# A change to a kernel

A Trainium2 kernel in raw Bass. Each change is traced through the code before it is run; then its result is given, and at the end why.

## The inputs

From the reference program:

~~~python
kernel_name = 'mk_decoder_postln_d1_seqx_r8_a6f1b9'
~~~

The reference program's inputs, by name, type and shape:

~~~text
x: float32 [4, 256, 512]
ctx_4096: float32 [4, 64, 512]
mask_1x1xSxS2_ff0: float32 [1, 1, 256, 64]
L0_attn_qkv_w: float32 [512, 1536]
L0_attn_qkv_b: float32 [1536]
L0_attn_out_w: float32 [512, 512]
L0_attn_out_b: float32 [512]
L0_xattn_q_proj_w: float32 [4096, 512]
L0_xattn_k_proj_w: float32 [1024, 512]
L0_xattn_v_proj_w: float32 [1024, 512]
L0_xattn_o_proj_w: float32 [512, 4096]
L0_xattn_q_norm_w: float32 [128]
L0_xattn_k_norm_w: float32 [128]
L0_ffn_gate_w: float32 [8, 512]
L0_ffn_base_w: float32 [512, 512]
L0_ffn_base_b: float32 [512]
L0_ffn_lora_A: float32 [8, 16, 512]
L0_ffn_lora_B: float32 [8, 512, 16]
~~~

## The kernel

This version passes the check below. Parts that the changes do not touch are left out, as marked.

~~~python
from contextlib import ExitStack
import concourse.bass as bass
from concourse import mybir
ALU = mybir.AluOpType
ACT = mybir.ActivationFunctionType
AX = mybir.AxisListType
F32 = mybir.dt.float32
F32R = mybir.dt.float32r
BF16 = mybir.dt.bfloat16
P = 128
B, SEQ, E = 4, 256, 512
NT = B * SEQ // P
KC = E // P
H, D = 32, 16
HQ = H // 4
NI = B * HQ
XH, XG, XD, XS = 32, 8, 128, 64
XR = XH // XG
NE, R = 8, 16
KS = 3 * D + 5
# ... lines 21 to 26 left out
def decoder_layer(nc, xT, x, ctxT, mask, wqkv, qkvb, wout, outb, wqT, wkT, wvT, woT, qn, kn,
                  gateT, baseT, baseb, loraAT, loraB, rope, ident, causal, order, out):
    with ExitStack() as ctx:
        base_at = 16512
        def at(name, kb, shape, dt):
            return nc.alloc_sbuf_tensor_at(name, shape, dt, offset=base_at + int(kb * KB))
        def sem(name):
            return ctx.enter_context(nc.semaphore(name))
        ps = ctx.enter_context(nc.psum_tensor("ps", [P, 8, 512], F32))
# ... lines 36 to 42 left out
        ropes = at("ropes", c0 + 1.5, [P, 2, 2, D], F32)
# ... lines 44 to 46 left out
        wkn = at("wkn", c0 + 1.875, [P, 1], F32)
        wqk = at("wqk", c0 + 1.9375, [P, 1], F32)
        small = at("small", c0 + 2, [P, 256], F32)
        junk = at("junk", 207, [P, P], F32)
        ones = at("ones", 207.5, [P, 32], F32)
        ctxraw = at("ctxraw", 20, [P, KC, B * XS], F32)
        knat = at("knat", 24, [P, 4, 512], F32)
        causf = at("causf", 32, [P, P], F32)
        kvraw = at("kvraw", 110, [P, 4, KC, 512], F32)
        wraw = at("wraw", 142, [P, 3, KC, 512], F32)
        ctxs = at("ctxs", 166, [P, 2, KC, B * XS], F32R)
        kvs = at("kvs", 174, [P, 2, 2, KC, 512], F32R)
        vx = at("vx", 20, [P, NI, 2, 4, D], F32)
        ws = at("ws", 36, [P, 2, 3, KC, 512], F32R)
        qraw = at("qraw", 84, [P, 2, 512], F32)
        qrot = at("qrot", 88, [P, 2, 512], F32)
        qlast = at("qlast", 98, [P, 2, 512], F32)
        qkvbs = at("qkvbs", 92, [P, 3, 512], F32)
        xraw = at("xraw", 98, [P, 2, KC, P], F32)
        xs = at("xs", 102, [P, 2, 2, KC, P], F32R)
        stk = at("stk", 110, [P, 2, 2, 4, 4, SEQ], F32R)
        cpt = at("cpt", 174, [P, 2, 4, 4, SEQ], F32R)
# ... lines 69 to 74 stand in the diff
        aT = at("aT", 80, [P, 2, 2, KC, P], F32R)
        attc = at("attc", 190, [P, 2, E], F32)
        x1c = at("x1c", 104, [P, 2, E], F32)
        ro = at("ro", 203, [P, 2, E], F32)
        xres = at("xres", 194, [P, 2, E], F32)
        outbs = at("outbs", 199, [P, E], F32)
        basebs = at("basebs", 139, [P, E], F32)
        yacc = at("yacc", 24, [P, NT, E], F32)
        x1T = at("x1T", 40, [P, 2, KC, B * SEQ], F32R)
        wqs = at("wqs", 72, [P, XR, 2, KC, P], F32R)
        wxs = at("wxs", 88, [P, XR, 2, E], F32R)
        vwa = at("vwa", 104, [P, 2, 2, 2, E], F32R)
        vwb = at("vwb", 191, [P, 2, 2, 2, E], F32R)
        pT = at("pT", 120, [P, 2, 2, 8, P], F32R)
        vsp = at("vsp", 136, [P, 2, B * XS], F32R)
        nrow = at("nrow", 138, [P, SEQ], F32)
        sT = at("sT", 20, [P, 2, SEQ], F32)
        keyc = at("keyc", 22, [P, B * XS], F32)
        qT = at("qT", 142, [P, 2, B * SEQ], F32)
        sq = at("sq", 150, [P, 2, B * SEQ], F32)
        wqraw = at("wqraw", 158, [P, XR, KC, P], F32)
        wxraw = at("wxraw", 166, [P, XR, E], F32)
# ... lines 97 to 103 left out
        x2T = at("x2T", 40, [P, 2, KC, B * SEQ], F32R)
        lowm = at("lowm", 191, [P, NT, P], F32)
        lowT = at("lowT", 195, [P, NT, P], F32)
        fo = at("fo", 160, [P, 2, E], F32)
        fout = at("fout", 164, [P, 2, E], F32)
        gl = at("gl", 168, [P, NT, NE + P], F32)
        route = at("route", 173, [P, 8, NT, NE], F32)
        wts = at("wts", 175, [P, 8, NT], F32)
        d_const, d_ctx, d_wo, d_f, d_crow, d_bias = map(
            sem, ("d_const", "d_ctx", "d_wo", "d_f", "d_crow", "d_bias"))
        d_stk = [sem(f"d_stk{b}") for b in range(B)]
        d_out = [sem(f"d_out{n}") for n in range(2)]
        d_kv = [sem(f"d_kv{n}") for n in range(4)]
        d_w = [sem(f"d_w{n}") for n in range(3)]
        d_x = [sem(f"d_x{n}") for n in range(2)]
        d_xres = [sem(f"d_xres{n}") for n in range(2)]
        d_wq = [sem(f"d_wq{n}") for n in range(XR)]
        d_wx = [sem(f"d_wx{n}") for n in range(XR)]
        consts_ready, dve_consts = sem("consts_ready"), sem("dve_consts")
        ctx_hi, ctx_lo, kv_hi, kv_lo = map(sem, ("ctx_hi", "ctx_lo", "kv_hi", "kv_lo"))
        k_mm, k_sq, k_ms, k_r, k_nat, k_tr, k_done = map(
            sem, ("k_mm", "k_sq", "k_ms", "k_r", "k_nat", "k_tr", "k_done"))
# ... lines 126 to 132 stand in the diff
            sem, ("v_ready", "pv", "ot_sb", "ob_mm", "o_rec", "o_norm"))
        wo_hi, wo_lo, a_copy, a_tr, a_hi, a_lo, o_mm, o_res, o_sum = map(
            sem, ("wo_hi", "wo_lo", "a_copy", "a_tr", "a_hi", "a_lo", "o_mm", "o_res", "o_sum"))
        o_stat, o_ve, o_rstd, x1_done, x1_tr, x1_hi, x1_free, y_init = map(
            sem, ("o_stat", "o_ve", "o_rstd", "x1_done", "x1_tr", "x1_hi", "x1_free", "y_init"))
        wq_hi, wq_lo, wx_hi, wx_lo = map(sem, ("wq_hi", "wq_lo", "wx_hi", "wx_lo"))
        q_mm, q_free, n_mm, n_row, n_tr, sx_mm = map(sem, ("q_mm", "q_free", "n_mm", "n_row", "n_tr", "sx_mm"))
        st_sb, st_tr, key_sb = sem("st_sb"), sem("st_tr"), sem("key_sb")
        n_sb, n_r, p_scaled, p_masked, p_max, p_sub, p_exp, p_sum, p_rec, p_norm = map(
            sem, ("n_sb", "n_r", "p_scaled", "p_masked", "p_max", "p_sub", "p_exp", "p_sum", "p_rec", "p_norm"))
        xt_mm, xt_hi, xt_lo, z_hi, z_lo = map(sem, ("xt_mm", "xt_hi", "xt_lo", "z_hi", "z_lo"))
        vw_mm, vw_hi, vw_free, y_mm, y_add = map(sem, ("vw_mm", "vw_hi", "vw_free", "y_mm", "y_add"))
        b_hi, b_lo, f_stat, f_ve, f_rstd, f_x2, f_tr, f_hi, f_lo, f_bias = map(
            sem, ("b_hi", "b_lo", "f_stat", "f_ve", "f_rstd", "f_x2", "f_tr", "f_hi", "f_lo", "f_bias"))
        g_mm, g_sb, r_step, r_exp = map(sem, ("g_mm", "g_sb", "r_step", "r_exp"))
        l_low, l_tr, l_sb, l_mm, h_sum, h_stat, h_ve, h_rstd, h_out = map(
            sem, ("l_low", "l_tr", "l_sb", "l_mm", "h_sum", "h_stat", "h_ve", "h_rstd", "h_out"))
        dve_passed, pool_passed = sem("dve_passed"), sem("pool_passed")
        NCONST = 8
        NSTK = 24 * 16
        def over(ap, n):
            return ap.unsqueeze(len(ap.shape)).broadcast_to([*ap.shape, n])
        def heads(ap, n):
            return ap.rearrange("p (a b) -> p a b", a=n)
        def place(i):
            return 1 - i // HQ % 2, i % HQ // 2, 2 * (i % 2)
        def stack(i, par, a, hp):
            slot, chunk, first = place(i)
            return stk[64 * par:64 * par + KS, slot, a, first + hp, chunk, :]
        def shift_rows(i, par):
            slot, chunk, first = place(i)
            return stk[64 * par + 2 * D:64 * par + 2 * D + 4, slot, 0, first:first + 2, chunk, :]
# ... lines 165 to 171 stand in the diff
        def rotated(t):
            return qlast if t == NT - 1 else qrot
        def top_of(i, c):
            return small[:, 112 + 8 * (i % 2) + 4 * c:116 + 8 * (i % 2) + 4 * c]
        def vws(b):
            return (vwa, vwb)[b // 2][:, b % 2]
        def f_bank(t):
            return (t + NT // 2) % NT if isinstance(t, int) else t - NT // 2
        def y_bank(c):
            return (7, 4)[c]
        block = ctx.enter_context(nc.Block())
        @block.sync
        def _(sp):
            sp.dma_start(ctxraw[:], ctxT).then_inc(d_ctx, 16)
            for n in range(4):
                sp.dma_start(kvraw[:, n], (wkT, wvT)[n // 2][n % 2]).then_inc(d_kv[n], 16)
                if n == 3:
                    for dst, src in ((identf[:], ident), (maskx[:], mask.rearrange("(c p) k -> p c k", p=P)),
                                     (qkvbs[:].rearrange("p a b -> p (a b)"), qkvb.partition_broadcast(P)),
                                     (ropes[:], rope), (wqn[:], qn), (wkn[:], kn),
                                     (orders[:], order.partition_broadcast(P)), (causf[:], causal)):
                        sp.dma_start(dst, src).then_inc(d_const, 16)
# ... lines 194 to 199 left out
            def x_load(t):
                sp.wait_ge(x_lo, t - 1)
                sp.wait_ge(x_hi, t - 1)
                sp.dma_start(xraw[:, t % 2], xT[t]).then_inc(d_x[t % 2], 16)
            def stack_rows(b, par, hp, group):
                rows = slice(D * (2 * hp + par), D * (2 * hp + par + 1))
                row = 64 * par + (0, D, 2 * D + 5)[group]
                pieces = (slice(0, 4, 2), slice(0, 4, 3), slice(1, 3))[group]
                sp.dma_start(stk[row:row + D, 1 - b % 2, :, hp, :, :].bitcast(F32).rearrange("p a c k -> p a (c k)"),
                             cpt[rows, b % 2, pieces, :, :].bitcast(F32).rearrange("p a c k -> p a (c k)")
                             ).then_inc(d_stk[b], 16)
# ... lines 211 to 218 left out
            def const_rows(slot):
                for par in range(2):
                    own = slice(64 * par + 2 * D, 64 * par + 2 * D + 5)
                    for half in range(1 - slot, 2):
                        sp.dma_start(stk[own, slot, :, 2 * half:2 * half + 2].bitcast(F32)
                                     .rearrange("p a h c k -> p a (h c k)"),
                                     stk[own, 0, :, 0:2].bitcast(F32).rearrange("p a h c k -> p a (h c k)")
# ... lines 226 to 231 left out
            sp.wait_ge(crow_done, 6)
# ... lines 233 to 239 left out
            sp.wait_ge(qk_hi, 4)
            sp.wait_ge(qk_lo, 4)
            stack_batch(0, between)
            sp.wait_ge(qk_hi, 8)
            sp.wait_ge(qk_lo, 8)
# ... lines 245 to 247 left out
            for b in range(2, B):
                sp.wait_ge(qk_hi, 4 * b + 4)
                sp.wait_ge(qk_lo, 4 * b + 4)
                sp.wait_ge(t_mm, 4 * HQ * (b - 1))
                stack_batch(b)
            sp.wait_ge(d_stk[3], NSTK)
# ... lines 254 to 298 left out
        def _(pool):
            def minus(hi, lo, raw):
                return nc.gpsimd.tensor_tensor(lo, raw, hi.bitcast(F32), ALU.subtract)
# ... lines 302 to 306 left out
            minus(ctxs[:, 0], ctxs[:, 1], ctxraw[:]).then_inc(ctx_lo, 1)
# ... lines 308 to 310 left out
            minus(kvs[:, 1, 0], kvs[:, 1, 1], kvraw[:, 1]).then_inc(kv_lo, 1)
# ... lines 312 to 315 left out
            def w_low(n):
                pool.wait_ge(d_w[n], 16)
                pool.wait_ge(w_hi, n + 1)
                minus(ws[:, 0, n], ws[:, 1, n], wraw[:, n]).then_inc(w_lo, 1)
            w_low(0)
            for s in range(2):
                pool.wait_ge(d_x[s], 16)
                pool.wait_ge(x_hi, s + 1)
                minus(xs[:, s, 0], xs[:, s, 1], xraw[:, s]).then_inc(x_lo, 1)
            pool.wait_ge(w_lo, 2)
            w_low(2)
            for t in range(2, NT):
                pool.wait_ge(d_x[t % 2], 16 * (t // 2) + 16)
                pool.wait_ge(x_hi, t + 1)
                minus(xs[:, t % 2, 0], xs[:, t % 2, 1], xraw[:, t % 2]).then_inc(x_lo, 1)
            pool.wait_ge(qkv_mm, 3 * NT)
            nc.gpsimd.memset(vst[:], 1.0).then_inc(v_ready, 1)
            pool.wait_ge(v_ready, 1)
            pool.wait_ge(qkv_free, 3 * NT + 6)
            def v_copy(i):
                if 3 <= i < NI // 2 + 3:
                    pool.wait_ge(m_zero, 2 * (i - 2))
                if i >= 2:
                    pool.wait_ge(pv, i - 1)
                nc.gpsimd.tensor_copy(vst[:, i % 2, :, :, 0:D], vx[:, i]).then_inc(v_ready, 1)
            def clear_shift(i):
                pool.wait_ge(t_mm, 4 * i + 4)
                pool.wait_ge(v_ready, i + 4)
                for par in range(2):
# ... lines 345 to 352 stand in the diff
                pool.wait_ge(wq_hi, h + 1)
                minus(wqs[:, j, 0], wqs[:, j, 1], wqraw[:, j]).then_inc(wq_lo, 1)
            pool.wait_ge(wo_hi, 1)
            minus(wos[:, 0], wos[:, 1], woraw[:]).then_inc(wo_lo, 1)
            wq_low(0, 0)
            wq_low(1, 1)
            pool.wait_ge(d_bias, 16)
            with pool.Fori(0, NT // 2) as u:
                for s in range(2):
                    pool.wait_ge(d_xres[s], 16 * u + 16)
                    nc.gpsimd.tensor_tensor(xres[:, s], xres[:, s], outbs[:], ALU.add).then_inc(o_res, 1)
                    pool.wait_ge(o_ve, 2 * u + s + 1)
                    nc.gpsimd.tensor_tensor(small[:, 64 + s:65 + s], small[:, 62 + s:63 + s], mhalf[:, 0:1],
                                            ALU.pow).then_inc(o_rstd, 1)
            def prob_of(j):
                return prob[:, j // 2, :, j % 2, :]
            def query_rms(h):
                pool.wait_ge(n_sb, h + 1)
                nc.gpsimd.tensor_tensor(small[:, 80:88], small[:, 72:80], mhalf[:], ALU.pow).then_inc(n_r, 1)
            def add_mask(h, j):
                p = prob_of(j)
                m = maskx[:].unsqueeze(1).broadcast_to([P, B, 2, XS])
# ... lines 375 to 385 left out
            def wx_low(h, j):
                pool.wait_ge(wx_hi, h + 1)
                minus(wxs[:, j, 0], wxs[:, j, 1], wxraw[:, j]).then_inc(wx_lo, 1)
# ... lines 389 to 395 left out
            def attend(g, more):
# ... lines 397 to 420 left out
                minus(vsp[:, 0], vsp[:, 1], VTx[:, g]).then_inc(z_lo, 1)
# ... lines 422 to 432 left out
            minus(gas[:, 0], gas[:, 1], garaw[:]).then_inc(b_lo, 1)
# ... lines 434 to 443 left out
            minus(bases[:, 0], bases[:, 1], baseraw[:]).then_inc(b_lo, 1)
# ... lines 445 to 453 left out
        def _(act):
            def copy(dst, src):
                return nc.scalar.activation(dst, src, ACT.Copy)
# ... lines 457 to 465 left out
            for u in range(4):
                act.wait_ge(k_tr, u + 1)
                n, t = u // 2, u % 2
                nc.scalar.activation(KTx[:, 4 * n:4 * n + 4, t * P:(t + 1) * P], heads(ps[:, 4 + u % 2, :], 4),
                                     ACT.Copy, scale=wqk[:, 0:1]).then_inc(k_done, 1)
            def qk_high(t, a):
                if t >= 4 and a == 0:
                    act.wait_ge(d_stk[t // 2 - 2], NSTK)
                act.wait_ge(qk_tr, 2 * t + a + 1)
                copy(compact(t, 2 * a), heads(ps[:, turned_bank(t, a), :], 4)).then_inc(qk_hi, 1)
            def x_high(t):
                act.wait_ge(d_x[t % 2], 16 * (t // 2) + 16)
                act.wait_ge(qkv_mm, 3 * t - 3)
                copy(xs[:, t % 2, 0], xraw[:, t % 2]).then_inc(x_hi, 1)
            def shift_out(i):
                act.wait_ge(m_tr, i + 1)
                for par in range(2):
                    copy(shift_rows(i, par), ps[0:4, 6, 0:SEQ].unsqueeze(1).broadcast_to([4, 2, SEQ])
                         ).then_inc(m_sb, 1)
            def exps(i, u):
# ... lines 486 to 488 left out
                nc.scalar.activation(pt[:, i % 2, u // 2, u % 2, :, :], heads(ps[:, 4 + u % 2, :], 2), ACT.Exp,
                                     scale=0.25).then_inc(s_exp, 1)
            def a_copies(u, s):
                act.wait_ge(o_norm, HQ * (u + 1))
                copy(heads(attc[:, s], HQ), att[:, bass.ds(u * HQ, HQ), s, :]).then_inc(a_copy, 1)
            def a_parts(u, s):
                t = 2 * u + s
                act.wait_ge(a_tr, t + 1)
                copy(aT[:, s, 0], heads(ps[:, 2 + s, :], 4)).then_inc(a_hi, 1)
            def x1_parts(u, s):
                t = 2 * u + s
                act.wait_ge(x1_tr, t + 1)
                copy(x1T[:, 0, :, bass.ds(t * P, P)], heads(ps[:, 6 + s, :], 4)).then_inc(x1_hi, 1)
                copy(yacc[:, t], x1c[:, s]).then_inc(y_init, 1)
            act.sem_inc(y_init, 2)
            def const_rows(par):
                own, first = const_of(par)
                rows = stk[own, 0, :, 0:2]
                queries_ = rows[:, 0].rearrange("p h c k -> p (h c) k")
                def column(ap, n):
                    return ap.unsqueeze(1).broadcast_to([5, n, P])
                mask_row = identf[own, first + 4:first + 5]
                nc.scalar.activation(queries_[:, :, 0:P], column(mask_row, 8), ACT.Copy, scale=MASK_A)
                nc.scalar.activation(queries_[:, :, P:], column(mask_row, 8), ACT.Copy, scale=0.0
                                     ).then_inc(crow_done, 1)
                for r in range(2):
                    head = first + 2 * par + r
                    nc.scalar.activation(rows[:, 1, r, :, 0:P], column(identf[own, head:head + 1], 4), ACT.Copy,
                                         scale=-1.0)
                    nc.scalar.activation(rows[:, 1, r, :, P:], column(small[own, 202 + r:203 + r], 4), ACT.Copy
                                         ).then_inc(crow_done, 1)
            act.wait_ge(kv_hi, 4)
            act.wait_ge(kv_lo, 4)
            act.wait_ge(dve_consts, 7)
            for t in range(NT):
                if t <= 1:
                    const_rows(t)
                if 1 <= t < NT - 1:
                    qk_high(t - 1, 0)
# ... lines 528 to 535 stand in the diff
                if k >= 2:
                    exps(k - 2, 0)
# ... lines 538 to 545 stand in the diff
                    a_copies(0, k - NI)
            a_parts(0, 0)
            act.wait_ge(a_tr, 1)
            a_copies(1, 0)
            a_parts(0, 1)
            with act.Fori(1, NT // 2 - 1) as u:
                act.wait_ge(a_tr, 2 * u)
                a_copies(u, 1)
                a_parts(u, 0)
                x1_parts(u - 1, 0)
                act.wait_ge(a_tr, 2 * u + 1)
                a_copies(u + 1, 0)
                a_parts(u, 1)
                x1_parts(u - 1, 1)
            act.wait_ge(a_tr, NT - 2)
            a_copies(NT // 2 - 1, 1)
            for u in range(NT // 2 - 2, NT // 2):
                for s in range(2):
                    if u == NT // 2 - 2:
                        a_parts(u + 1, s)
                    x1_parts(u, s)
            def q_parts(g, j, nh):
                act.wait_ge(q_mm, 8 * g + 2 * j + nh + 1)
                sl = slice(nh * 512, nh * 512 + 512)
                nc.scalar.activation(sq[:, j % 2, sl], ps[:, nh, :], ACT.Square)
                copy(qT[:, j % 2, sl], ps[:, nh, :]).then_inc(q_free, 1)
            def xt_high(g, k):
                act.wait_ge(xt_mm, 4 * g + k + 1)
                copy(pT[:, 0, k // 2, 4 * (k % 2):4 * (k % 2) + 4, :], heads(ps[:, 4, :], 4)).then_inc(xt_hi, 1)
            def norm_row(g, j):
                act.wait_ge(n_mm, XR * g + j + 1)
                copy(nrow[:], ps[:, 3, 0:SEQ]).then_inc(n_row, 1)
            def scores_copy(g, j):
                act.wait_ge(sx_mm, XR * g + j + 1)
                copy(sT[:].rearrange("p a k -> p (a k)"), ps[:, 2, :]).then_inc(st_sb, 1)
            def keys_copy(g):
                act.wait_ge(sx_mm, XR * g)
                copy(keyc[:], KTx[:, g, :]).then_inc(key_sb, 1)
            def vw_high(g, n):
                act.wait_ge(vw_mm, 8 * g + n + 2)
                pair, head = n // 4, n % 4
                for d in range(2):
                    last = copy(vws(2 * pair + d)[XS * (head % 2):XS * (head % 2 + 1), 0, head // 2, :],
# ... lines 589 to 594 left out
            def z_high(g):
                act.wait_ge(vw_mm, 8 * g + 1)
                copy(vsp[:, 0], VTx[:, g, :]).then_inc(z_hi, 1)
            def group(g, one, two):
                if one:
                    keys_copy(g)
                for n in range(2):
                    if one:
                        q_parts(g, 0, n)
                    if two:
# ... lines 605 to 607 left out
                if one:
# ... lines 609 to 611 left out
                if two:
# ... lines 613 to 615 left out
                if one:
                    q_parts(g, 1, 1)
                if two:
# ... lines 619 to 621 left out
                if one:
                    exp_of(g, 0)
                if one:
# ... lines 625 to 628 left out
                if two:
                    vw_high(g - 1, 4)
                    vw_high(g - 1, 5)
                if one:
# ... lines 633 to 636 left out
                if two:
                    vw_high(g - 1, 6)
                    vw_high(g - 1, 7)
                if one:
# ... lines 641 to 645 left out
            def last_projection(g):
# ... lines 647 to 656 left out
                copy(gas[:, 0], garaw[:]).then_inc(b_hi, 1)
# ... lines 658 to 660 left out
                copy(bases[:, 0], baseraw[:]).then_inc(b_hi, 1)
# ... lines 662 to 665 left out
            def x2_parts(t, s):
                act.wait_ge(f_tr, t + 1)
                copy(x2T[:, 0, :, bass.ds(t * P, P)], heads(ps[:, s, :], 4)).then_inc(f_hi, 1)
            def gates_out(t, s):
                act.wait_ge(g_mm, t + 1)
                copy(gl[:, t], ps[:, 2 + s, 0:NE + P]).then_inc(g_sb, 1)
# ... lines 672 to 681 left out
            for n in range(2):
                act.wait_ge(l_tr, n + 1)
                copy(lowT[:, 4 * n:4 * n + 4], heads(ps[:, 2 + n, :], 4)).then_inc(l_sb, 1)
            def sum_out(t, s):
                act.wait_ge(l_mm, t + 1)
                act.wait_ge(h_out, t + 1)
                copy(fo[:, s], ps[:, f_bank(t), :]).then_inc(h_sum, 1)
# ... lines 689 to 694 left out
        def _(dve):
            tt = nc.vector.tensor_tensor
            def high(hi, raw):
                return nc.vector.tensor_copy(hi, raw)
            def stats(src, at6, at2, step, n):
                nc.vector.bn_stats(small[:, at6:at6 + 6], src).then_inc(step, 1)
                dve.wait_ge(step, n + 1)
                dve.sem_inc(dve_passed, 1)
                nc.vector.bn_aggr(small[:, at2:at2 + 2], small[:, at6:at6 + 6]).then_inc(step, 1)
                dve.wait_ge(step, n + 2)
            dve.sem_inc(qkv_free, 6)
# ... lines 706 to 718 left out
            def key_scale(u):
                dve.wait_ge(k_r, u + 1)
                tt(heads(knat[:, u], 4), heads(ps[:, u, :], 4), over(small[:, 32 + 4 * u:36 + 4 * u], XD),
# ... lines 722 to 726 left out
            def value_out(v):
                dve.wait_ge(v_mm, v + 1)
                nc.vector.tensor_copy(VTx[:, 2 * v:2 * v + 2], heads(ps[:, 6 + v % 2, :], 2)).then_inc(v_done, 1)
# ... lines 730 to 732 left out
            def x_high(u, s):
                dve.wait_ge(d_x[s], 16 * u + 16)
                high(xs[:, s, 0], xraw[:, s]).then_inc(x_hi, 1)
# ... lines 736 to 759 left out
            dve.wait_ge(w_lo, 1)
            tt(ws[:, 1, 1], wraw[:, 1], ws[:, 0, 1].bitcast(F32), ALU.subtract).then_inc(w_lo, 1)
            w_high(2)
            value_out(2)
            value_out(3)
            nc.vector.tensor_copy(causb[:], causf[:]).then_inc(dve_consts, 1)
            nc.vector.tensor_scalar(diagb[:], identf[:], MASK_A, None, ALU.mult).then_inc(dve_consts, 1)
            for par in range(2):
                own, first = const_of(par)
                nc.vector.tensor_scalar(small[own, 200:201], identf[own, first + 4:first + 5], MASK_B, None, ALU.mult
                                        ).then_inc(dve_consts, 1)
                dve.wait_ge(dve_consts, 4 + 2 * par)
                last = tt(small[own, 202:204], small[own, 200:201].broadcast_to([5, 2]),
                          identf[own, first + 2 * par:first + 2 * par + 2], ALU.subtract)
                last.then_inc(dve_consts, 1)
            dve.wait_ge(kv_lo, 4)
            def project(t):
                u, s = t // 2, t % 2
                if t > 0:
                    dve.wait_ge(rope_done, 2 * t)
                for n in range(2):
                    dve.wait_ge(qkv_mm, 3 * t + n + 1)
# ... lines 782 to 805 stand in the diff
                dve.wait_ge(qkv_mm, 3 * t + 3)
                tt(vx[:, u * HQ:(u + 1) * HQ, s, :, 0:D],
                   ps[:, 3 * s + 2, :].rearrange("p (a j d) -> p a j d", a=HQ, j=4),
                   qkvbs[:, 2].rearrange("p (a j d) -> p a j d", a=HQ, j=4), ALU.add).then_inc(qkv_free, 1)
            def qk_low(t, a):
                dve.wait_ge(qk_hi, 2 * t + a + 1)
                tt(compact(t, 2 * a + 1), heads(ps[:, turned_bank(t, a), :], 4), compact(t, 2 * a).bitcast(F32),
                   ALU.subtract).then_inc(qk_lo, 1)
            for t in range(NT - 1):
                project(t)
                value_rows(t)
                if t >= 1:
# ... lines 818 to 824 stand in the diff
                    dve.wait_ge(m_tr, i - 1)
                nc.vector.tensor_reduce(heads(top_of(i, c), 2),
                                        ps[:, 2 * c:2 * c + 2, :].rearrange("p r (j k) -> p r j k", j=2), AX.X, ALU.max
                                        ).then_inc(s_max, 1)
            def ot_out(i):
                dve.wait_ge(pv, i + 1)
                if i >= 1:
                    dve.wait_ge(ob_mm, i)
                nc.vector.tensor_copy(ot[:], ps[:, 7, 0:SEQ]).then_inc(ot_sb, 1)
            out_of = ps[:, 7, SEQ:].rearrange("p (h d) -> p h d", d=2 * D)
            def norm_out(i):
                dve.wait_ge(ob_mm, i + 1)
                nc.vector.reciprocal(small[:, 192:200], out_of[:, :, D]).then_inc(o_rec, 1)
                dve.wait_ge(o_rec, i + 1)
                tt(att[:, i].rearrange("p c (j d) -> p (c j) d", d=D), out_of[:, :, 0:D], over(small[:, 192:200], D),
                   ALU.mult).then_inc(o_norm, 1)
            for k in range(NI + 1):
                if k < NI:
                    score_max(k, 0)
                if k >= 3:
                    ot_out(k - 3)
# ... lines 846 to 855 stand in the diff
                    dve.wait_ge(d_wo, 16)
                    dve.wait_ge(d_stk[2], NSTK)
                    high(wos[:, 0], woraw[:]).then_inc(wo_hi, 1)
            def wq_high(g, j):
                dve.wait_ge(d_wq[j], 16 * g + 16)
                high(wqs[:, j, 0], wqraw[:, j]).then_inc(wq_hi, 1)
            dve.wait_ge(wo_lo, 1)
            wq_high(0, 0)
            wq_high(0, 1)
            dve.sem_inc(x1_free, 2)
            def a_low(t, s):
                dve.wait_ge(a_hi, t + 1)
                tt(aT[:, s, 1], heads(ps[:, 2 + s, :], 4), aT[:, s, 0].bitcast(F32), ALU.subtract).then_inc(a_lo, 1)
            def x1_low(t, s):
                dve.wait_ge(x1_hi, t + 1)
                own = bass.ds(t * P, P)
                tt(x1T[:, 1, :, own], heads(ps[:, 6 + s, :], 4), x1T[:, 0, :, own].bitcast(F32),
                   ALU.subtract).then_inc(x1_free, 1)
            def layer1a(t, s):
                dve.wait_ge(o_mm, t + 1)
                dve.wait_ge(o_res, t + 1)
                tt(ro[:, s], ps[:, 4 + s, :], xres[:, s], ALU.add).then_inc(o_sum, 1)
# ... lines 878 to 886 left out
            ot_out(NI - 2)
            norm_out(NI - 2)
            ot_out(NI - 1)
            a_low(0, 0)
            norm_out(NI - 1)
# ... lines 892 to 913 left out
            def scores_out(g, j):
                dve.wait_ge(st_tr, XR * g + j + 1)
                dve.wait_ge(n_r, XR * g + j + 1)
                tt(prob[:, j // 2, :, j % 2, :], heads(ps[:, 2, :], 8), over(small[:, 80:88], XS), ALU.mult
# ... lines 918 to 928 left out
            def xt_low(g, k):
                dve.wait_ge(xt_hi, 4 * g + k + 1)
                own = slice(4 * (k % 2), 4 * (k % 2) + 4)
                tt(pT[:, 1, k // 2, own, :], heads(ps[:, 4, :], 4), pT[:, 0, k // 2, own, :].bitcast(F32),
                   ALU.subtract).then_inc(xt_lo, 1)
            def vw_low(g, n):
                dve.wait_ge(vw_hi, 8 * g + n + 1)
                pair, head = n // 4, n % 4
                for d in range(2):
                    own = slice(XS * (head % 2), XS * (head % 2 + 1))
                    last = tt(vws(2 * pair + d)[own, 1, head // 2, :], ps[XS * d:XS * (d + 1), 5 + n % 2, :],
                              vws(2 * pair + d)[own, 0, head // 2, :].bitcast(F32), ALU.subtract)
                last.then_inc(vw_free, 1)
            def y_sum(g, b, c):
                dve.wait_ge(y_mm, 8 * g + 2 * b + c + 1)
                tt(yacc[:, 2 * b + c], ps[:, y_bank(c), :], yacc[:, 2 * b + c], ALU.add).then_inc(y_add, 1)
# ... lines 945 to 947 left out
            def group(g, one, two, more):
                if two:
# ... lines 950 to 954 left out
                if one:
                    mean_square(g, 0)
                if two:
                    vw_low(g - 1, 0)
                    vw_low(g - 1, 1)
                if one:
                    scores_out(g, 0)
                if two:
                    xt_low(g - 1, 2)
                if one:
                    row_max(g, 0)
                if two:
# ... lines 967 to 971 left out
                if one:
                    row_sum(g, 0)
                if one:
                    mean_square(g, 1)
                if two:
                    y_sum(g - 1, 0, 0)
                if one:
                    scores_out(g, 1)
                if two:
                    y_sum(g - 1, 0, 1)
                if one:
                    row_max(g, 1)
                if two:
                    vw_low(g - 1, 4)
                    vw_low(g - 1, 5)
                if more:
                    next_wq(g, 2)
                if one:
                    row_sum(g, 1)
                if two:
                    y_sum(g - 1, 1, 0)
                if one:
                    mean_square(g, 2)
                if two:
                    vw_low(g - 1, 6)
                    vw_low(g - 1, 7)
                if one:
                    scores_out(g, 2)
                    dve.wait_ge(vw_mm, 8 * g + 1)
# ... lines 1001 to 1010 stand in the diff
                    y_sum(g - 1, 2, 0)
                if one:
                    row_sum(g, 2)
                    mean_square(g, 3)
                if two:
                    y_sum(g - 1, 2, 1)
                if one:
                    scores_out(g, 3)
                if two:
                    y_sum(g - 1, 3, 0)
                    y_sum(g - 1, 3, 1)
                if one:
                    row_max(g, 3)
            wq_high(0, 2)
            wq_high(0, 3)
            dve.wait_ge(y_init, NT + 2)
            group(0, True, False, True)
            with dve.Fori(1, XG - 1) as g:
                group(g, True, True, True)
            group(XG - 1, True, True, False)
            def layer2a(t, s):
                dve.wait_ge(y_add, 8 * (XG - 1) + t + 3)
# ... lines 1033 to 1041 left out
            def x2_low(t, s):
                dve.wait_ge(f_hi, t + 1)
                own = bass.ds(t * P, P)
                tt(x2T[:, 1, :, own], heads(ps[:, s, :], 4), x2T[:, 0, :, own].bitcast(F32), ALU.subtract
# ... lines 1046 to 1058 left out
            y_sum(g, 0, 0)
            vw_low(g, 6)
            vw_low(g, 7)
            y_sum(g, 0, 1)
            layer2a(0, 0)
            y_sum(g, 1, 0)
            layer2a(1, 1)
            y_sum(g, 1, 1)
            layer2b(0, 0, True)
            y_sum(g, 2, 0)
            layer2b(1, 1, True)
            for b, c in ((2, 1), (3, 0), (3, 1)):
                y_sum(g, b, c)
# ... lines 1072 to 1081 left out
            one, two = route[:, 1], route[:, 4]
# ... lines 1083 to 1092 left out
            then(tt(one, route[:, 0], over(wts[:, 1], NE), ALU.is_equal))
            then(nc.vector.scalar_tensor_tensor(out=route[:, 2], in0=one, scalar=-3e38, in1=logits,
# ... lines 1095 to 1100 left out
            then(tt(two, route[:, 3], over(wts[:, 1], NE), ALU.is_equal))
# ... lines 1102 to 1106 left out
            then(tt(one, one, over(wts[:, 6], NE), ALU.mult))
            then(tt(two, two, over(wts[:, 7], NE), ALU.mult))
            then(tt(route[:, 5], one, two, ALU.add))
# ... lines 1110 to 1137 left out
        def _(pe):
# ... lines 1139 to 1149 left out
            for i, (a, b) in enumerate(((0, 0), (1, 0), (0, 1))):
                if i == 1:
                    pe.wait_ge(ctx_lo, 1)
                elif i == 2:
# ... lines 1154 to 1163 left out
            for v in range(4):
# ... lines 1165 to 1167 left out
                for g in range(2):
                    own = slice((2 * (v % 2) + g) * XD, (2 * (v % 2) + g + 1) * XD)
                    last = product(ps[:, 6 + v % 2, g * B * XS:(g + 1) * B * XS],
                                   lambda a, k: kvs[:, v // 2, a, k, own], lambda b, k: ctxs[:, b, k, :])
# ... lines 1172 to 1181 left out
            def turn_qk(t, a):
                pe.wait_ge(rope_done, 2 * t + 2)
                for c in range(4):
                    last = turn(ps[:, turned_bank(t, a), c * P:(c + 1) * P], rotated(t)[:, a, c * P:(c + 1) * P])
                last.then_inc(qk_tr, 1)
            for t in range(NT):
                s = t % 2
                pe.wait_ge(x_lo, t + 1)
                for n in range(3):
                    if t == 0:
                        pe.wait_ge(w_lo, n + 1)
                    pe.wait_ge(qkv_free, 3 * t + n + 1)
                    product(ps[:, 3 * s + n, :], lambda a, k: xs[:, s, a, k, :],
                            lambda b, k: ws[:, b, n, k, :]).then_inc(qkv_mm, 1)
                    if n == 1 and 1 <= t < NT - 1:
                        if t >= 2:
                            pe.wait_ge(qk_lo, 2 * t - 2)
                        turn_qk(t - 1, 0)
                        turn_qk(t - 1, 1)
# ... lines 1201 to 1209 left out
            def turn_x1(t, s):
                pe.wait_ge(x1_done, t + 1)
                pe.wait_ge(o_norm, NI)
                pe.wait_ge(x1_free, t + 1)
                for k in range(KC):
                    last = turn(ps[:, 6 + s, k * P:(k + 1) * P], x1c[:, s, k * P:(k + 1) * P])
                last.then_inc(x1_tr, 1)
            def natural(i, c):
                if c == 0 and i % HQ == 0:
                    pe.wait_ge(d_stk[i // HQ], NSTK)
                if c == 0 and i >= NI // 2:
                    pe.wait_ge(m_zero, 2 * (i - NI // 2) + 2)
                if i == 0:
                    pe.wait_ge(qkv_free, 3 * NT + (2, 4)[c])
                else:
                    pe.wait_ge(s_max, 2 * i + c - 1)
                for hp in range(2):
                    for par in range(2):
                        mm(ps[:, 2 * c + par, hp * SEQ:(hp + 1) * SEQ], stack(i, par, 0, hp)[:, c * P:(c + 1) * P],
                           stack(i, par, 1, hp), start=hp == 0, stop=False)
                for par in range(2):
                    last = mm(heads(ps[:, 2 * c + par, :], 2)[:, :, c * P:(c + 1) * P], diagb[:],
                              causb[:].unsqueeze(1).broadcast_to([P, 2, P]), start=False, stop=True)
                last.then_inc(s_mm, 1)
# ... lines 1234 to 1242 stand in the diff
            def turned(i, kc):
# ... lines 1244 to 1250 stand in the diff
                    for par in range(2):
                        mm(ps[:, 4 + par, hp * SEQ:(hp + 1) * SEQ], stack(i, par, 1, hp)[:, kc * P:(kc + 1) * P],
                           stack(i, par, 0, hp), start=hp == 0, stop=False)
                for par in range(2):
                    mm(heads(ps[:, 4 + par, :], 2)[:, :, kc * P:(kc + 1) * P], causb[:],
                       diagb[:].unsqueeze(1).broadcast_to([P, 2, P]), start=False, stop=True).then_inc(t_mm, 1)
            def values(i):
# ... lines 1258 to 1264 stand in the diff
                    for j in range(4):
                        last = mm(ps[32 * j:32 * j + 2 * D, 7, 0:SEQ], vst[:, i % 2, kc, j, :],
                                  pt[:, i % 2, kc, j % 2, j // 2, :], start=kc == 0, stop=kc == 1)
                last.then_inc(pv, 1)
            def turn_out(i):
                pe.wait_ge(ot_sb, i + 1)
                for c in range(2):
                    last = turn(ps[:, 7, SEQ + c * P:SEQ + (c + 1) * P], ot[:, c * P:(c + 1) * P])
                last.then_inc(ob_mm, 1)
            pe.wait_ge(d_crow, 6 * 16)
            for k in range(NI + 2):
                if k < NI:
                    natural(k, 0)
                if 1 <= k <= NI:
                    turn_max(k - 1)
                if k >= 2:
                    turned(k - 2, 0)
                if k >= 3:
                    values(k - 3)
# ... lines 1284 to 1299 stand in the diff
                    turn_att(k - NI, k - NI)
            values(NI - 1)
            def queries(g, j, nh):
                pe.wait_ge(wq_lo, XR * g + j + 1)
                pe.wait_ge(q_free, 8 * g + 2 * j + nh + 1)
                product(ps[:, nh, :], lambda a, k: wqs[:, j, a, k, :],
                        lambda b, k: x1T[:, b, k, nh * 512:(nh + 1) * 512]).then_inc(q_mm, 1)
            pe.wait_ge(wo_lo, 1)
            pe.wait_ge(s_exp, 4 * NI)
            out_product(0, 0)
            turn_out(NI - 1)
            with pe.Fori(1, NT // 2) as u:
                turn_att(2 * u, 0)
                out_product(2 * u - 1, 1)
                turn_x1(2 * u - 2, 0)
                turn_att(2 * u + 1, 1)
                out_product(2 * u, 0)
                turn_x1(2 * u - 1, 1)
            out_product(NT - 1, 1)
            turn_x1(NT - 2, 0)
            pe.wait_ge(x1_free, NT // 2 + 2)
            queries(0, 0, 0)
# ... lines 1322 to 1377 left out
            def group(g, one, two):
                for n in range(2):
                    if one and (n or two):
                        queries(g, 0, n)
                    if two:
                        turn_probs(g - 1, n)
                if one:
                    queries(g, 1, 0)
                    norms_scores(g, 0)
                if two:
                    values_out(g - 1, 0)
                    values_out(g - 1, 1)
                if one:
                    turn_scores(g, 0)
                    queries(g, 1, 1)
                if two:
# ... lines 1394 to 1397 left out
                if one:
                    queries(g, 2, 0)
                    norms_scores(g, 1)
                if two:
                    outputs(g - 1, 0, 0)
                if one:
                    turn_scores(g, 1)
                    queries(g, 2, 1)
                if two:
# ... lines 1407 to 1409 left out
                if one:
                    queries(g, 3, 0)
                if two:
                    outputs(g - 1, 1, 0)
                if one:
                    norms_scores(g, 2)
                if two:
                    values_out(g - 1, 6)
                    values_out(g - 1, 7)
                if one:
                    turn_scores(g, 2)
                    queries(g, 3, 1)
                if two:
                    outputs(g - 1, 1, 1)
                    outputs(g - 1, 2, 0)
                if one:
                    norms_scores(g, 3)
                if two:
                    outputs(g - 1, 2, 1)
                if one:
                    turn_scores(g, 3)
                if two:
# ... lines 1432 to 1504 left out
def tables(np):
    half = D // 2
    freq = (1.0 / np.float32(10000.0) ** (np.arange(half, dtype=np.float32) / np.float32(half))).astype(np.float32)
# ... lines 1508 to 1510 left out
    rope = rope.reshape(2, P, 2, D).transpose(1, 0, 2, 3)
# ... lines 1512 to 1549 left out
~~~

## The check

Each version is built for the chip and then run in the instruction-level simulator with its race detector on. The run must end, and the outputs must be finite and agree with the reference within bounds. A version can fail by a data race, a semaphore race, a deadlock, NaN or inf, wrong values, a read of memory that it has not written, or a refusal by the build. The simulator fills memory that was never written with NaN and refuses most reads of bytes that still belong to an earlier tile. The race detector takes semaphore waits and drains, with what follows from them, as order. Queue order serves between TensorE's matmuls and transposes, except in the row-tile case below; on another engine it does not order a compute instruction's write after an earlier compute instruction's read, whatever the distance. It also counts as data races, when nothing orders them, two engines on one PSUM bank and 32-partition quadrant, reads included; two matmuls from different row tiles of one tiling mode into one bank and quadrant; and two Pool instructions in which different Q7 cores both read or both write the same 16 partitions, the cores being counted from each operand's start partition. A wait on an engine's compute instruction covers its earlier compute instructions. Most reads of SBUF or PSUM bytes last written under another tensor's name are refused, padding included.

## Change 1, to the kernel above

~~~diff
--- before.py
+++ after.py
@@ -69,6 +69,7 @@
         pt = at("pt", 36, [P, 2, 2, 2, 2, SEQ], F32)
         vst = at("vst", 52, [P, 2, 2, 4, 2 * D], F32)
         ot = at("ot", 54, [P, SEQ], F32)
+        qkraw = at("qkraw", 56, [P, 2, 2, 4, P], F32)
         att = at("att", 88, [P, NI, 2, 64], F32)
         woraw = at("woraw", 72, [P, KC, 512], F32)
         wos = at("wos", 174, [P, 2, KC, 512], F32R)
@@ -126,7 +127,7 @@
         v_mm, v_done = sem("v_mm"), sem("v_done")
         w_hi, w_lo, x_hi, x_lo = map(sem, ("w_hi", "w_lo", "x_hi", "x_lo"))
         qkv_mm, qkv_free, rope_step, rope_done = map(sem, ("qkv_mm", "qkv_free", "rope_step", "rope_done"))
-        crow_done, qk_tr, qk_hi, qk_lo = map(sem, ("crow_done", "qk_tr", "qk_hi", "qk_lo"))
+        crow_done, qk_tr, qk_raw, qk_hi, qk_lo = map(sem, ("crow_done", "qk_tr", "qk_raw", "qk_hi", "qk_lo"))
         s_mm, s_max, m_tr, m_sb, m_zero, t_mm, s_exp = map(
             sem, ("s_mm", "s_max", "m_tr", "m_sb", "m_zero", "t_mm", "s_exp"))
         v_ready, pv, ot_sb, ob_mm, o_rec, o_norm = map(
@@ -165,7 +166,9 @@
         def compact(t, piece):
             return cpt[:, t // 2 % 2, piece, :, (t % 2) * P:(t % 2 + 1) * P]
         def turned_bank(t, a):
-            return 7 if t == NT - 1 else (4 if t == NT - 2 else 6) + a
+            return 6 if t == NT - 1 else 6 + a
+        LAST_ROTATION = range(2, 8)
+        LAST_TURNS = (8, 9)
         def const_of(par):
             first = 64 * par + 2 * D
             return slice(first, first + 5), first
@@ -345,8 +348,22 @@
                     if par:
                         pool.wait_ge(m_zero, 2 * i + 1)
                     nc.gpsimd.memset(shift_rows(i, par).bitcast(F32), 0.0).then_inc(m_zero, 1)
+            def qk_split(t, a):
+                pool.wait_ge(qk_raw, 2 * (t - NT + 2) + a + 1)
+                pool.wait_ge(d_stk[1], NSTK)
+                raw = qkraw[:, t - NT + 2, a]
+                nc.gpsimd.tensor_copy(compact(t, 2 * a), raw).then_inc(qk_hi, 1)
+                pool.wait_ge(qk_hi, 2 * t + a + 1)
+                minus(compact(t, 2 * a), compact(t, 2 * a + 1), raw).then_inc(qk_lo, 1)
+                pool.wait_ge(qk_lo, 2 * t + a + 1)
+            def qk_split_at(i):
+                return {3: (NT - 2, 0), 4: (NT - 2, 1), 8: (NT - 1, 0), 9: (NT - 1, 1)}[i]
             for i in range(NI):
                 v_copy(i)
+                if i in (3, 4, 8, 9):
+                    if i - 3 < NI // 2 and i >= 3:
+                        pool.wait_ge(m_zero, 2 * (i - 2))
+                    qk_split(*qk_split_at(i))
                 if 2 <= i < NI // 2 + 2:
                     clear_shift(i - 2)
             def wq_low(h, j):
@@ -528,8 +545,11 @@
                     qk_high(t - 1, 1)
                 if t + 2 < NT:
                     x_high(t + 2)
-            qk_high(NT - 2, 0)
-            qk_high(NT - 2, 1)
+            def qk_copy(t, a):
+                act.wait_ge(qk_tr, 2 * t + a + 1)
+                copy(qkraw[:, t - NT + 2, a], heads(ps[:, turned_bank(t, a), :], 4)).then_inc(qk_raw, 1)
+            qk_copy(NT - 2, 0)
+            qk_copy(NT - 2, 1)
             for k in range(1, NI + 2):
                 if k <= NI:
                     shift_out(k - 1)
@@ -538,8 +558,8 @@
                     exps(k - 2, 1)
                     exps(k - 2, 2)
                     exps(k - 2, 3)
-                if k <= 2:
-                    qk_high(NT - 1, k - 1)
+                if k in LAST_TURNS:
+                    qk_copy(NT - 1, k - LAST_TURNS[0])
                 if k >= NI:
                     if k == NI:
                         act.wait_ge(d_stk[3], NSTK)
@@ -782,24 +802,28 @@
                     tt(qraw[:, n], ps[:, 3 * s + n, :], qkvbs[:, n], ALU.add).then_inc(qkv_free, 1)
                 dve.wait_ge(qkv_free, 3 * t + 8)
                 if t == NT - 1:
-                    dve.wait_ge(x_hi, NT)
-                    dve.wait_ge(x_lo, NT)
-                elif t > 0:
+                    return
+                if t > 0:
                     dve.wait_ge(qk_tr, 2 * t)
+                for step in range(6):
+                    rotate(t, step)
+            def rotate(t, step):
+                s = t % 2
                 raw = qraw[:].rearrange("p n (h d) -> p (n h) d", d=D)
                 rot = rotated(t)[:].rearrange("p n (h d) -> p (n h) d", d=D)
-                for a in range(2):
-                    half = slice((1 - a) * D // 2, (2 - a) * D // 2)
-                    own = slice(a * D // 2, (a + 1) * D // 2)
+                n = step % 2
+                if step < 2:
+                    half = slice((1 - n) * D // 2, (2 - n) * D // 2)
+                    own = slice(n * D // 2, (n + 1) * D // 2)
                     sin = ropes[:, s, 1, own].unsqueeze(1).broadcast_to([P, 2 * H, D // 2])
                     tt(rot[:, :, own], raw[:, :, half], sin, ALU.mult).then_inc(rope_step, 1)
-                dve.wait_ge(rope_step, 4 * t + 2)
-                for n in range(2):
+                elif step < 4:
+                    dve.wait_ge(rope_step, 4 * t + 2)
                     cos = ropes[:, s, 0, :].unsqueeze(1).broadcast_to([P, H, D])
                     tt(qraw[:, n].rearrange("p (h d) -> p h d", d=D),
                        qraw[:, n].rearrange("p (h d) -> p h d", d=D), cos, ALU.mult).then_inc(rope_step, 1)
-                dve.wait_ge(rope_step, 4 * t + 4)
-                for n in range(2):
+                else:
+                    dve.wait_ge(rope_step, 4 * t + 4)
                     tt(rotated(t)[:, n], qraw[:, n], rotated(t)[:, n], ALU.add).then_inc(rope_done, 1)
             def value_rows(t):
                 u, s = t // 2, t % 2
@@ -818,7 +842,6 @@
                     qk_low(t - 1, 0)
                     qk_low(t - 1, 1)
             project(NT - 1)
-            value_rows(NT - 1)
             def score_max(i, c):
                 dve.wait_ge(s_mm, 2 * i + c + 1)
                 if c == 0 and i >= 2:
@@ -846,10 +869,11 @@
                 if k < NI:
                     score_max(k, 1)
                 if k == 0:
-                    qk_low(NT - 2, 0)
-                    qk_low(NT - 2, 1)
-                elif k <= 2:
-                    qk_low(NT - 1, k - 1)
+                    value_rows(NT - 1)
+                    dve.wait_ge(x_hi, NT)
+                    dve.wait_ge(x_lo, NT)
+                if k in LAST_ROTATION:
+                    rotate(NT - 1, k - LAST_ROTATION[0])
                 if k >= 3:
                     norm_out(k - 3)
                 if k == 3 * HQ:
@@ -1001,10 +1025,11 @@
                     wx_high(g, 0)
                     wx_high(g, 1)
                     row_max(g, 2)
+                if two:
+                    y_sum(g - 1, 1, 1)
+                if one:
                     wx_high(g, 2)
                     wx_high(g, 3)
-                if two:
-                    y_sum(g - 1, 1, 1)
                 if more:
                     next_wq(g, 3)
                 if two:
@@ -1234,9 +1259,11 @@
             def turn_max(i):
                 pe.wait_ge(s_max, 2 * i + 2)
                 if i == 0:
-                    pe.wait_ge(qk_lo, 2 * NT - 4)
+                    pe.wait_ge(qk_raw, 1)
                 else:
                     pe.wait_ge(m_sb, 2 * i)
+                if i in LAST_TURNS:
+                    pe.wait_ge(qk_raw, 3 + i - LAST_TURNS[0])
                 for c in range(2):
                     last = turn(ps[0:4, 6, c * P:(c + 1) * P], top_of(i, c))
                 last.then_inc(m_tr, 1)
@@ -1244,7 +1271,7 @@
                 if kc == 0:
                     pe.wait_ge(m_sb, 2 * i + 2)
                 if i == 0 and kc == 0:
-                    pe.wait_ge(qk_lo, 2 * NT - 2)
+                    pe.wait_ge(qkv_free, 3 * NT + 6)
                 else:
                     pe.wait_ge(s_exp, 4 * i + 2 * kc)
                 for hp in range(2):
@@ -1258,7 +1285,7 @@
                 pe.wait_ge(s_exp, 4 * i + 4)
                 pe.wait_ge(v_ready, i + 2)
                 if i == 0:
-                    pe.wait_ge(qk_lo, 2 * NT)
+                    pe.wait_ge(qk_raw, 2)
                 else:
                     pe.wait_ge(o_norm, i)
                 for kc in range(2):
@@ -1284,16 +1311,14 @@
                 if k < NI:
                     natural(k, 1)
                 if k == 0:
-                    pe.wait_ge(qkv_free, 3 * NT + 6)
+                    pe.wait_ge(qk_lo, 2 * NT - 4)
                     turn_qk(NT - 2, 0)
                     turn_qk(NT - 2, 1)
-                elif k == 1:
-                    turn_qk(NT - 1, 0)
                 if k >= 2:
                     turned(k - 2, 1)
-                if k == 2:
-                    pe.wait_ge(qk_lo, 2 * NT - 1)
-                    turn_qk(NT - 1, 1)
+                if k in LAST_TURNS:
+                    pe.wait_ge(m_sb, 2 * k)
+                    turn_qk(NT - 1, k - LAST_TURNS[0])
                 if k >= 3:
                     turn_out(k - 3)
                 if k >= NI:
~~~

### Trace

1. Hunks in order.
 - `qkraw` added at 56 KB, `[P,2,2,4,P]` F32.
 - Semaphore `qk_raw` added.
 - `turned_bank`: t=6 now uses banks 6 and 7; t=7 uses bank 6 twice. `LAST_ROTATION`=2..7, `LAST_TURNS`=(8,9).
 - Pool: `qk_split` at i=3,4,8,9 writes `cpt` and increments `qk_hi`, `qk_lo`.
 - ACT: `qk_copy` replaces `qk_high` for t=6,7, with t=7 moved to k=8,9.
 - DVE: `rotate` split into six steps. For t=7 they run at k=2..7, `value_rows(7)` moves to k=0, and `qk_low` for t=6,7 is removed.
 - Cross phase: `y_sum(g-1,1,1)` moves before `wx_high(g,2)` and `wx_high(g,3)`.
 - PE: waits changed in `turn_max`, `turned`, `values`; turns of t=7 moved to k=8,9.

2. Space. `qkraw` is 2·2·4·128·4 = 8192 B, so 56..64 KB. `pt` is 36..52, `vst` 52..54, `ot` 54..55, `woraw` 72..80: disjoint. `ws` (36..84) lies below it. ACT writes `qkraw` only after `qk_tr` 13, and PE issues that turn after every product, so the matmul reads of `ws` are done. The Pool and DVE reads of `ws` precede `w_lo`, on which the products waited. Later `x1T` (40..72) covers it. `x1T` needs all 32 outputs, `natural(24,0)` waits `d_stk[3]`, and SP's batch 3 waits `qk_lo` 16, which follows Pool's last read of `qkraw`. No clash among the printed tensors.

3. Banks at k=0. Does `turn_qk(6)` hit a bank still read? Banks 6 and 7 last held t=5, read by ACT (`qk_hi` 12) and by DVE `qk_low(5,1)` (`qk_lo` 12). The new `pe.wait_ge(qk_lo, 2 * NT - 4)` is 12, and `qk_low` itself waited on `qk_hi`. Both readers are covered. `turn_max(0)` then rewrites bank 6 after `qk_raw` 1, and `values(0)` rewrites bank 7 after `qk_raw` 2.

4. Removed `qk_lo` waits. `turned(0,0)` writes banks 4 and 5, which held t=7 columns n=1,2. `qkv_free` starts at 6 and gains 24, so 30 is the value after `value_rows(7)`, and the new wait is 3·8+6 = 30. `natural(0,1)` needs 28 for banks 2 and 3: 27 after t=6, 28 after `project(7)` n=0. Those are still met inside `project(7)` before DVE enters its k loop.

5. DVE at k=0. Does delaying `value_rows(7)` block anything? `score_max(0,1)` needs `natural(0,1)`, which needs only 28. Pool waits for 30 before `v_copy(0)`, first needed by `values(0)` at PE k=3. The waits `x_hi` and `x_lo` of 8 come from ACT and Pool earlier in their programs. No cycle.

6. Rotation of t=7. Step 0 at k=2 writes `qlast` (98..102 KB), where `xraw` lay; the readers of `xraw` are covered by those waits. `qraw` was written in `project(7)`, followed by `wait_ge(qkv_free, 29)`. Steps 2,3 wait `rope_step` 30; steps 4,5 wait 32; `rope_done` reaches 16 at k=7. `att` is 32·512 B = 16 KB, 88..104. `att[20]` is the first to touch `qlast`, at k=23, after `ob_mm` 21, behind PE's turns at k=8,9. `att[0]` over `qrot` waits `ob_mm` 1, behind `turn_qk(6)`. `att[8..19]` over `qkvbs` follows the `o_rec` wait, which covers DVE's older reads.

7. Bank 6 at k=8 and 9. PE k=8: `turn_max(7)`, later wait `m_sb` 16, which is `shift_out(7)` finished, then `turn_qk(7,0)`. ACT k=8: `shift_out(7)`, `exps(6)`, `qk_copy(7,0)` raising `qk_raw` to 3. PE k=9: `turn_max(8)` waits 3, then `m_sb` 18, `turn_qk(7,1)`. ACT k=9 raises 4, and `turn_max(9)` at k=10 waits 4. Could it hang? `exps(6,2..3)` need `turned(6,1)`, issued before the turn at k=8. DVE's `norm_out(5)` at k=8 waits `turn_out(5)`, after `turn_qk`, whose `rope_done` came at DVE k=7. It progresses. The waits inside `exps` are left out.

8. Pool `qk_split`. Waits on `qk_raw`: 1,2,3,4 for the four calls. At i=8 `v_copy(8)` waits `pv` 7, given at PE k=9, by which time `qk_raw` 3 is due. At i=9 `pv` 8 comes at k=10 and `turn_max(9)` there already needs `qk_raw` 4 from ACT alone. Pool does not hold ACT up. Target: t=6,7 use `cpt` slot 1, last read by batch 1 DMAs, closed by `pool.wait_ge(d_stk[1], NSTK)`. Shapes are `[P,4,128]` on both sides; all operands are SBUF.

9. Q7 core rule. `clear_shift` memsets start at partitions 32 and 96, so its cores differ from those of a full-height copy. Before the split at i=3 the wait is `m_zero` 2, the total after `clear_shift(0)`; at i=4, 4; at i=8, 12; at i=9, 14. After it, `qk_split` ends on its own `qk_lo` wait before `clear_shift(i-2)`. Inside it, `qk_hi` orders the subtract after the copy. All ordered.

10. Semaphores with two writers. `qk_hi`: ACT gives 12, Pool 13..16. Can Pool's 13th arrive before ACT's 12th? Pool waits `qk_raw` from a later ACT instruction, so no. `qk_lo`: DVE gives 12, and Pool's 13th follows ACT's copy, which follows PE's wait on 12. SP's waits 12 and 16 each have one meaning.

11. F32R rounding. `nc.gpsimd.tensor_copy(compact(t, 2 * a), raw)` writes F32R on Pool where ACT did before. Pool already writes F32R through `minus`. The Trainium skill does not say how a Pool copy rounds to that type; this remains a small risk.

12. Cross phase. Does `y_mm` for (1,1) depend on `wx_high(g,2)`? DVE has passed `scores_out(g,2)`, so PE has passed `turn_scores(g,2)` and `queries(g,3,0)`, which already waited the same `wq_lo`. Next is `queries(g,3,1)`, whose bank was freed by ACT's part of j=2, needed for that norm. Then `outputs(g-1,1,1)` follows, with its bank 4 released by `y_sum(g-1,0,1)`. `wxs` of g serves `values_out(g)`, in the next group. The printed lines show no cycle; waits inside `outputs` are left out.

13. Weighing. No fault was found. The riskiest new access is the write of `cpt` slot 1 by Pool amid `clear_shift`, closed by `d_stk[1]`, the `m_zero` wait and the final `qk_lo` wait. Bank 6 reuse is closed by `m_sb` and `qk_raw`. The forecast is that the version passes, with doubt over the omitted lines and the Pool copy's rounding.

Verdict before the run: it passes the check (chance of passing: 82 in 100).

### Result

The version passed the check. It also gave the right result on a Trainium2 chip.

## Why change 1 passed

A near version failed with a data race:

~~~text
RaceCondition: Serialization hazard (Pool instruction with Q7 core 2 writing SBUF partitions 32-47 then Pool instruction with Q7 core 0 writing SBUF partitions 32-47): the earlier instruction is Pool instruction #32 and engine Pool is only synchronized with Pool instructions through #31 when the current instruction issues; two Q7 cores both reading, or both writing, the same 16 SBUF partitions at the same time can corrupt data and hang the Pool engine (seen on trn2 hardware). Make the Pool engine wait for the earlier instruction's completion before it issues the current one.
Earlier instruction:
[cut]
~~~

From that version to this one:

~~~diff
--- before.py
+++ after.py
@@ -356,4 +356,5 @@
                 pool.wait_ge(qk_hi, 2 * t + a + 1)
                 minus(compact(t, 2 * a), compact(t, 2 * a + 1), raw).then_inc(qk_lo, 1)
+                pool.wait_ge(qk_lo, 2 * t + a + 1)
             def qk_split_at(i):
                 return {3: (NT - 2, 0), 4: (NT - 2, 1), 8: (NT - 1, 0), 9: (NT - 1, 1)}[i]
~~~

The version passes. It was most exposed where `qk_split` was put between `v_copy(i)` and `clear_shift(i - 2)`.

`minus(compact(t, 2 * a), compact(t, 2 * a + 1), raw)` writes all 128 partitions from start 0, so core 2 writes partitions 32-47. The next Pool instruction is the memset of `shift_rows(i, par)`, which for par 0 starts at partition 64·0 + 2·16 = 32, so core 0 writes there.

At i=3 `clear_shift(1)` waits `t_mm` 8 and `v_ready` 5. The fifth `v_ready` is `v_copy(3)`, which precedes the split. Only the added `pool.wait_ge(qk_lo, 2 * t + a + 1)`, 13 for (6, 0), covers the subtract.

The near version lacks that line. Its message fits: Pool was synchronized through #31, likely the `tensor_copy` covered by the `qk_hi` wait, while #32, likely the subtract, was open when core 0 wrote 32-47.

The rule comes from the message and from the check, which counts the cores from each operand's start partition; the Trainium skill's GPSIMD page adds that consecutive Pool instructions are no barrier between cores. In the other direction, `m_zero` is waited for before the split.

The near version on a chip: not run.

The trace in hindsight. The forecast was right. Step 9 decided it: it named the different cores of the memsets at 32 and 96, and the closing `qk_lo` wait "before `clear_shift(i-2)`". The near run shows that wait is needed. Step 13 ranked the same access as riskiest. Its `m_zero` values recount to 2, 4, 12 and 14.



Step 7 left the waits inside `exps` unseen and step 12 those inside `outputs`; the pass shows no deadlock from either. Step 11 left open how a Pool copy rounds to F32R; the simulator's bounds held, and the right result on the chip shows that the rounding did no harm there, though not how the copy rounds.

To carry over. When a full-height Pool instruction is inserted before one that starts at another partition, and both read or both write the same 16 partitions, check that a wait on the inserted instruction or on a later Pool compute instruction, or an explicit drain, stands between them; waits on earlier Pool work do not cover it.
